# A change to a kernel

A Trainium2 kernel in Tile. Each change is traced through the code before it is run; then its result is given, and at the end why.

## The inputs

From the reference program:

~~~python
kernel_name = 'mk_recurrent_d2_jaxref_r8_4446d7'
~~~

The reference program's inputs, by name, type and shape:

~~~text
L0_attn_x: float32 [32, 256, 128]
L0_attn_Wq1: float32 [128, 128]
L0_attn_Wk1: float32 [128, 128]
L0_attn_Wq2: float32 [128, 128]
L0_attn_Wk2: float32 [128, 128]
L0_attn_Wv: float32 [128, 128]
L0_attn_Wout: float32 [128, 128]
L0_ffn_gate_w: float32 [128, 8]
L0_ffn_bias: float32 [8]
L0_ffn_up_w: float32 [8, 128, 512]
L0_ffn_up_b: float32 [8, 512]
L0_ffn_down_w: float32 [8, 512, 128]
L0_ffn_down_b: float32 [8, 128]
L0_ffn_sw_up: float32 [128, 512]
L0_ffn_sb_up: float32 [512]
L0_ffn_sw_down: float32 [512, 128]
L0_ffn_sb_down: float32 [128]
L1_attn_q_w: float32 [128, 128]
L1_attn_k_w: float32 [128, 128]
L1_attn_v_w: float32 [128, 128]
L1_attn_o_w: float32 [128, 128]
L1_attn_o_b: float32 [128]
L1_attn_unity_scale: float32 []
L1_ffn_wg: float32 [128, 8]
L1_ffn_w1: float32 [8, 128, 512]
L1_ffn_b1: float32 [8, 512]
L1_ffn_w2: float32 [8, 512, 128]
L1_ffn_b2: float32 [8, 128]
~~~

## The kernel

This version passes the check below. Parts that the changes do not touch are left out, as marked.

~~~python
from contextlib import ExitStack
from itertools import chain
from types import SimpleNamespace
import concourse.bass as bass
import concourse.tile as tile
from concourse import mybir
from concourse.bass_utils import run_bass_kernel_spmd
from concourse.masks import make_identity, make_upper_triangular
from concourse._compat import with_exitstack
F32 = mybir.dt.float32
BF16 = mybir.dt.bfloat16
I32 = mybir.dt.int32
# ... lines 13 to 15 left out
PSUM = bass.MemoryType.PSUM
DRAM = bass.MemoryType.DRAM
P = 128
S = 256
NH = 16
D = 8
E = 8
NX = E + 1
FF = 512
NFC = FF // P
PT = 512
TT = PT // P
NK = 124
QB = 64
NQB = S // QB
# ... lines 31 to 36 left out
def bc(ap, axis, n):
    ap = ap.unsqueeze(axis)
    shape = list(ap.shape)
    shape[axis] = n
    return ap.to_broadcast(shape)
@with_exitstack
def model_kernel(ctx: ExitStack, tc: tile.TileContext, a: dict, out: bass.AP):
    nc = tc.nc
    B = a["x"].shape[0]
    T = B * S
    NT = T // P
    NP = T // PT
    NEARLY = NP // 2
    CAP = 2 * ((T + E - 1) // E)
# ... lines 51 to 54 left out
    const = ctx.enter_context(tc.tile_pool(name="const", bufs=1))
    dram = ctx.enter_context(tc.tile_pool(name="scratch", bufs=1, space=DRAM))
    NB = 2 * T // TB + E
    disp0 = dram.tile([NB * TB, P], F32, name="disp0")
    moe0 = dram.tile([NB * TB, P], F32, name="moe0")
    part = dram.tile([NP, P, 2, TT, P], F32, name="part")
    x1 = dram.tile([NP, P, TT, P], F32, name="x1")
    disp = dram.tile([E * CAP, P], F32, name="disp")
    moe = dram.tile([E * CAP, P], F32, name="moe")
    ident = const.tile([P, P], F32, name="ident")
    make_identity(nc, ident)
    identb = const.tile([P, P], BF16, name="identb")
    nc.vector.tensor_copy(identb, ident)
# ... lines 68 to 70 left out
    nc.gpsimd.iota(riota, [[-1, E]], base=E, channel_multiplier=0,
                   allow_small_or_imprecise_dtypes=True)
    hmask = const.tile([P, 4], F32, name="hmask")
    nc.sync.dma_start(hmask, a["hmask"])
    xn = const.tile([P, NT, P], F32, name="xn")
    logit = const.tile([P, NT, E], F32, name="logit")
    tri = const.tile([P, P], F32, name="tri")
    make_upper_triangular(nc, tri, val=1.0, diag=True)
# ... lines 79 to 91 left out
    def layernorm(pool, src, dst, n):
# ... lines 93 to 101 left out
        for i in range(n):
            nc.vector.tensor_scalar(dst[:, i, :], src[:, i, :], mv[:, i, 0:1], rs[:, i : i + 1],
                                    ALU.subtract, ALU.mult)
    def top2(pool, lg, n):
        ri = bc(riota, 1, n)
        found = []
        cur = lg
        for k in range(2):
# ... lines 110 to 112 left out
            nc.vector.tensor_tensor(eq, cur, bc(m, 2, E), ALU.is_equal)
            nc.vector.tensor_tensor(eq, eq, ri, ALU.mult)
# ... lines 115 to 117 left out
            nc.vector.tensor_tensor(oh, ri, bc(r, 2, E), ALU.is_equal)
            found.append((m, r, oh))
            if k == 0:
                rest = pool.tile([P, n, E], F32, tag="tkrest", name="tkrest")
                nc.vector.scalar_tensor_tensor(rest, oh, -OFF, lg, ALU.mult, ALU.add)
                cur = rest
        return found
    def counted(rp, pool, tag, oh0, oh1):
        NK2 = 2 * NT
        ohs = rp.tile([P, E, 2, NT], F32, name=f"{tag}ohs")
        for k, oh in enumerate((oh0, oh1)):
            nc.vector.tensor_copy(ohs[:, :, k, :], oh.rearrange("p n e -> p e n"))
        ohf = ohs.rearrange("p e k n -> p e (k n)")
        pst = pool(f"{tag}tot")
        for e in range(E):
            nc.tensor.matmul(pst[:NK2, e : e + 1], lhsT=ohf[:, e, :], rhs=ones[:, 0:1],
                             start=True, stop=True)
        tot = rp.tile([P, E], F32, name=f"{tag}tot")
        nc.vector.tensor_copy(tot[:NK2], pst[:NK2, :E])
        totb = rp.tile([P, E, P], F32, name=f"{tag}totb")
        nc.vector.tensor_copy(totb[:NK2], bc(tot[:NK2], 2, P))
        pos = []
        for i in range(2):
            ps = pool(f"{tag}pos").rearrange("p (e n) -> p e n", n=P)
            for e in range(4):
                o = ps[:, e, :NK2]
                nc.tensor.matmul(o, lhsT=tri, rhs=ohf[:, 4 * i + e, :], start=True, stop=False)
                nc.tensor.matmul(o, lhsT=totb[:NK2, 4 * i + e, :], rhs=stri[:NK2, :NK2],
                                 start=False, stop=True)
            pos.append(ps)
        return ohf, tot, pos
# ... lines 149 to 168 stand in the diff
        nc.scalar.dma_start(gw, a["gate_w"])
        nc.scalar.dma_start(gb, a["bias"].partition_broadcast(P))
        xs = []
        def load(p):
            x = wk.tile([P, TT, P], F32, tag="x", name="x", bufs=4)
            nc.sync.dma_start(x, xin[:, p * TT : (p + 1) * TT, :])
# ... lines 175 to 180 stand in the diff
        nc.scalar.dma_start(upb, a["sb_up"])
        nc.scalar.dma_start(dnb, a["sb_down"].partition_broadcast(P))
        nc.vector.tensor_scalar(dnb, dnb, 0.1, None, ALU.mult)
        vzs = []
        for n in range(2):
            vz = w0.tile([P, 2, NH, 32], F32, name=f"vz{n}")
            nc.gpsimd.memset(vz, 0.0)
            vzs.append(vz)
        zero = w0.tile([P, 256], F32, name="zero")
        nc.gpsimd.memset(zero, 0.0)
        def clear(rows):
            n, step = rows.shape[0], 256
            for i in range(0, n, step):
                m = min(step, n - i)
                nc.sync.dma_start(rows[i : i + m, :].rearrange("(p s) d -> p (s d)", p=P),
                                  zero[:, : m // P * P])
        def mm_tile(name):
            return ps_m.tile([P, 512], F32, tag="mm", name=name)
        def begin(p, x):
            t = slice(p * TT, (p + 1) * TT)
            layernorm(wk, x, xn[:, t, :], TT)
# ... lines 202 to 212 stand in the diff
        for p in range(NP):
            if p + 2 < NP:
                x.append(load(p + 2))
            if p == 1:
                clear(disp0)
            begin(p, x[p])
        nc.sync.dma_start(wqkvo, a["wqkvo"])
        nc.sync.dma_start(keymask, a["keymask"])
        nc.sync.dma_start(ob, a["o_b"].partition_broadcast(P))
        us = w0.tile([P, 1], F32, name="us")
        nc.sync.dma_start(us, a["unity"].partition_broadcast(P))
        nc.scalar.activation(us, us, AF.Sigmoid)
        nc.vector.tensor_scalar(us, us, D ** -0.5, None, ALU.mult)
        nc.vector.tensor_scalar(qscale, hmask, us, None, ALU.mult)
        with ExitStack() as cr:
            rp = cr.enter_context(tc.tile_pool(name="rp0", bufs=1))
            (_, _, oh0), (_, _, oh1) = top2(rp, logit, NT)
            ohf, tot, pos = counted(rp, mm_tile, "g", oh0, oh1)
            psn = mm_tile("psn")
            nc.tensor.matmul(psn[:, :E], lhsT=ones[: 2 * NT, :], rhs=tot[: 2 * NT], start=True, stop=True)
            NJ = T // TB
            starts = rp.tile([P, NJ], F32, name="starts")
            nc.gpsimd.iota(starts, [[TB, NJ]], base=0, channel_multiplier=0,
                           allow_small_or_imprecise_dtypes=True)
            more = rp.tile([P, E, NJ], F32, name="more")
            nc.vector.tensor_tensor(more, bc(psn[:, :E], 2, NJ), bc(starts, 1, E), ALU.is_gt)
            nb = rp.tile([P, E], F32, name="nb")
            nc.vector.tensor_reduce(nb, more, AX.X, ALU.add)
            ends = nb
            for d in (1, 2, 4):
                e2 = rp.tile([P, E], F32, name=f"ends{d}")
                nc.vector.tensor_copy(e2[:, :d], ends[:, :d])
                nc.vector.tensor_tensor(e2[:, d:], ends[:, d:], ends[:, : E - d], ALU.add)
                ends = e2
            base = rp.tile([P, E], F32, name="base")
            nc.vector.tensor_tensor(base, ends, nb, ALU.subtract)
            nc.vector.tensor_scalar(base, base, float(TB), -1.0, ALU.mult, ALU.add)
            own = rp.tile([P, E, 2 * NT], F32, name="own")
            for e in range(E):
                nc.vector.scalar_tensor_tensor(own[:, e, :], pos[e // 4][:, e % 4, : 2 * NT],
                                               base[:, e : e + 1], ohf[:, e, :], ALU.add, ALU.mult)
            slot = rp.tile([P, 2 * NT], F32, name="slot")
            nc.vector.tensor_reduce(slot, own.rearrange("p e n -> p n e"), AX.X, ALU.add)
            nc.vector.tensor_copy(slot0.rearrange("p k n -> p (k n)"), slot)
            blk = rp.tile([P, NB], F32, name="blk")
            nc.gpsimd.iota(blk, [[1, NB]], base=0, channel_multiplier=0,
                           allow_small_or_imprecise_dtypes=True)
            row = rp.tile([P, 1], F32, name="row")
            nc.gpsimd.iota(row, [[0, 1]], base=0, channel_multiplier=1,
                           allow_small_or_imprecise_dtypes=True)
            ex0 = rp.tile([P, NB], F32, name="ex0")
            nc.vector.tensor_scalar(ex0, blk, ends[:, 0:1], None, ALU.is_ge)
            for e in range(1, E - 1):
                nc.vector.scalar_tensor_tensor(ex0, blk, ends[:, e : e + 1], ex0, ALU.is_ge, ALU.add)
            nc.vector.tensor_scalar(ex0, ex0, float(P), row, ALU.mult, ALU.add)
# ... lines 268 to 270 left out
            for k, oh in enumerate((oh0, oh1)):
                nc.vector.tensor_tensor(oh, oh, sc, ALU.mult)
                nc.vector.tensor_reduce(gate0[:, k, :], oh, AX.X, ALU.add)
            den = rp.tile([P, NT], F32, name="den")
            nc.vector.tensor_tensor(den, gate0[:, 0, :], gate0[:, 1, :], ALU.add)
            nc.vector.tensor_scalar(den, den, 1e-6, None, ALU.add)
            nc.vector.reciprocal(den, den)
            nc.vector.tensor_scalar(den, den, 0.1, None, ALU.mult)
            nc.vector.tensor_tensor(gate0, gate0, bc(den, 1, 2), ALU.mult)
        ce = c0.enter_context(ExitStack())
        ek = ce.enter_context(tc.tile_pool(name="ek0", bufs=2))
        def dispatch():
            for n in range(NT):
                for k in range(2):
                    nc.gpsimd.indirect_dma_start(
                        out=disp0[:, :],
                        out_offset=bass.IndirectOffsetOnAxis(ap=slot0[:, k, n : n + 1], axis=0),
# ... lines 288 to 354 stand in the diff
            dn = mm_tile("dn").rearrange("p (i c) -> p i c", i=TT)
            for i in range(TT):
                for f in range(NFC):
                    nc.tensor.matmul(dn[:, i, :], lhsT=hs[:, f, i * P : (i + 1) * P],
                                     rhs=dnw[:, f, :], start=(f == 0), stop=(f == NFC - 1))
                if i < TT - 1:
# ... lines 361 to 391 stand in the diff
                out=wt, out_offset=None, in_=a["wexp"][:, :],
                in_offset=bass.IndirectOffsetOnAxis(ap=wrow[:, i : i + 1], axis=0),
            )
            xd = ek.tile([P, TB // P, P], F32, tag="xd", name="xd", bufs=4)
            nc.sync.dma_start(xd, disp0[i * TB : (i + 1) * TB, :].rearrange("(p s) d -> p s d", p=P))
            return wt, xd
        def experts():
            got = {i: fetch(i) for i in range(2)}
            last = None
            for i in range(NB + 1):
                if i < NB:
                    if i + 2 < NB:
                        got[i + 2] = fetch(i + 2)
                    wt, xd = got.pop(i)
                    pst = mm_tile("xdt")
                    for s in range(TB // P):
                        nc.tensor.transpose(pst[:, s * P : (s + 1) * P], xd[:, s, :], ident)
                    xdT = ek.tile([P, TB], F32, tag="xdT", name="xdT")
                    nc.vector.tensor_copy(xdT, pst[:, :TB])
                    yield
                    ha = ek.tile([P, NFC, TB], F32, tag="ha", name="ha", bufs=3)
                    for h in range(2):
                        psu = mm_tile("eup")
                        for f in (2 * h, 2 * h + 1):
                            pu = psu[:, (f % 2) * TB : (f % 2 + 1) * TB]
# ... lines 417 to 420 left out
                        yield
                if last is not None:
                    j, wl, hl = last
                    psd = mm_tile("edn")[:, :TB].rearrange("p (s c) -> p s c", s=TB // P)
# ... lines 425 to 430 left out
                    nc.vector.tensor_tensor(od, psd, bc(wl[:, NW - P : NW], 1, TB // P), ALU.add)
                    nc.sync.dma_start(moe0[j * TB : (j + 1) * TB, :].rearrange("(p s) d -> p s d", p=P), od)
                    yield
                if i < NB:
                    last = (i, wt, ha)
        def combine0(p):
            t = slice(p * TT, (p + 1) * TT)
            x = load(p)
            so = bk.tile([P, 2, TT, P], F32, tag="soin", name="soin")
            nc.sync.dma_start(so, part[p])
# ... lines 441 to 448 left out
            yield
            acc = so[:, 1]
            for i in range(TT):
                for k in range(2):
                    nc.vector.scalar_tensor_tensor(acc[:, i, :], rows[:, k, i, :],
                                                   gate0[:, k, p * TT + i : p * TT + i + 1],
                                                   acc[:, i, :], ALU.mult, ALU.add)
            mx = wk.tile([P, TT], F32, tag="mx", name="mx")
            nc.vector.tensor_reduce(mx, acc, AX.X, ALU.max, apply_absolute_value=True)
            nc.vector.tensor_scalar(mx, mx, 1e-6, None, ALU.add)
            nc.vector.reciprocal(mx, mx)
            yield
            nc.vector.tensor_tensor(acc, acc, bc(mx, 2, P), ALU.mult)
            nc.scalar.activation(acc, acc, AF.Silu)
            nc.gpsimd.tensor_tensor(acc, acc, so[:, 0], ALU.mult)
            nc.gpsimd.tensor_tensor(x, x, acc, ALU.add)
            nc.sync.dma_start(x1[p], x)
            yield
            layernorm(wk, x, xn[:, t, :], TT)
            yield
            pst1 = mm_tile("pst1")
            for i in range(TT):
                nc.tensor.transpose(pst1[:, i * P : (i + 1) * P], xn[:, p * TT + i, :], ident)
            xnT1 = wk.tile([P, PT], F32, tag="xnT1", name="xnT1")
            nc.scalar.copy(xnT1, pst1)
            yield
            psl = mm_tile("psl")
            pl = psl[:, : TT * E].rearrange("p (i e) -> p i e", e=E)
            for i in range(TT):
                nc.tensor.matmul(pl[:, i, :], lhsT=xnT1[:, i * P : (i + 1) * P], rhs=wg1,
                                 start=True, stop=True)
            nc.vector.tensor_copy(logit[:, t, :], pl)
            yield
# ... lines 482 to 493 stand in the diff
                    pass
                clear(disp)
            if p == 5 * NP // 8:
                for _ in blocks:
# ... lines 498 to 511 stand in the diff
                if n % 2:
# ... lines 513 to 519 stand in the diff
            for _ in combine0(p):
                pass
    res = ctx.enter_context(tc.tile_pool(name="res1", bufs=1))
    w1 = res.tile([P, E, FF], F32, name="w1")
    w2 = res.tile([P, E, NFC, P], F32, name="w2")
    b1 = res.tile([P, E, NFC], F32, name="b1")
    b2 = res.tile([P, E, P], F32, name="b2")
    nc.sync.dma_start(b1, a["b1"])
    nc.sync.dma_start(b2, a["b2"].partition_broadcast(P))
    for e in range(E):
        nc.sync.dma_start(w1[:, e, :], a["w1"][:, e, :])
        nc.sync.dma_start(w2[:, e], a["w2"][:, e])
    sres = res.tile([P, max(1, NEARLY) * TT, P], F32, name="sres")
    with ExitStack() as cr:
        rp = cr.enter_context(tc.tile_pool(name="rp", bufs=1))
        ps_r = cr.enter_context(tc.tile_pool(name="ps_r", bufs=3, space=PSUM))
        NK2 = 2 * NT
        (m0, r0, oh0), (_, r1, oh1) = top2(rp, logit, NT)
        rs = rp.tile([P, 2, NT], F32, name="rs")
        for k, r in enumerate((r0, r1)):
            nc.vector.tensor_copy(rs[:, k, :], r)
        ohf, _, pos = counted(rp, lambda name: ps_r.tile([P, 512], F32, tag="r", name=name),
                              "h", oh0, oh1)
        own = rp.tile([P, E, NK2], F32, name="own")
        for i in range(2):
            nc.vector.tensor_tensor(own[:, 4 * i : 4 * i + 4, :], pos[i][:, :, :NK2],
                                    ohf[:, 4 * i : 4 * i + 4, :], ALU.mult)
        loc = rp.tile([P, 2, NT], F32, name="loc")
        locf = loc.rearrange("p k n -> p (k n)")
        nc.vector.tensor_reduce(locf, own.rearrange("p e n -> p n e"), AX.X, ALU.add)
# ... lines 550 to 552 left out
        nc.vector.tensor_scalar(slot, rs, -float(CAP), float(E * CAP - 1), ALU.mult, ALU.add)
        nc.vector.tensor_scalar(loc, loc, float(CAP), None, ALU.min)
        nc.vector.tensor_tensor(slot, slot, loc, ALU.add)
        nc.vector.tensor_copy(gidx, slot)
        drop = rp.tile([P, 2, NT], F32, name="drop")
        nc.vector.tensor_scalar(drop, valid, -SKIP, SKIP, ALU.mult, ALU.add)
        nc.vector.tensor_tensor(slot, slot, drop, ALU.add)
        nc.vector.tensor_copy(sidx, slot)
        ex = rp.tile([P, NT, E], F32, name="ex")
        nc.vector.tensor_tensor(ex, logit, bc(m0, 2, E), ALU.subtract)
        nc.scalar.activation(ex, ex, AF.Exp)
        z = rp.tile([P, NT], F32, name="z")
        nc.vector.tensor_reduce(z, ex, AX.X, ALU.add)
        nc.vector.reciprocal(z, z)
        nc.vector.tensor_tensor(ex, ex, bc(z, 2, E), ALU.mult)
        for k, oh in enumerate((oh0, oh1)):
            nc.vector.tensor_tensor(oh, oh, ex, ALU.mult)
            nc.vector.tensor_reduce(gate[:, k, :], oh, AX.X, ALU.add)
        nc.vector.tensor_tensor(z, gate[:, 0, :], gate[:, 1, :], ALU.add)
        nc.vector.reciprocal(z, z)
        nc.vector.tensor_tensor(gate, gate, bc(z, 1, 2), ALU.mult)
        nc.vector.tensor_tensor(gate, gate, valid, ALU.mult)
    for k in range(2):
        for n in range(NT):
            nc.gpsimd.indirect_dma_start(
                out=disp[:, :],
                out_offset=bass.IndirectOffsetOnAxis(ap=sidx[:, k, n : n + 1], axis=0),
                in_=xn[:, n, :], in_offset=None,
                bounds_check=E * CAP - 1, oob_is_err=False,
            )
    class Attention:
        def __init__(self, c, name, pairs):
            self.ak = c.enter_context(tc.tile_pool(name=f"ak{name}", bufs=2))
            self.pa = c.enter_context(tc.tile_pool(name=f"pa{name}", bufs=2, space=PSUM))
            self.pa1 = c.enter_context(tc.tile_pool(name=f"pb{name}", bufs=1, space=PSUM))
            self.seqs = [(p, b, dst) for p, dst in pairs for b in range(2)]
            self.steps = self.all()
        def pm(self, name):
            return self.pa1.tile([P, 512], F32, tag="pm", name=name)
        def prepare(self, p, b):
            ak = self.ak
            t0 = p * TT + 2 * b
            pst = self.pm("apst")
            for i in range(2):
                nc.tensor.transpose(pst[:, i * P : (i + 1) * P], xn[:, t0 + i, :], ident)
            xT = ak.tile([P, S], F32, tag="axT", name="axT")
            nc.scalar.copy(xT, pst[:, :S])
            xk = ak.tile([P, NQB, NK], F32, tag="axk", name="axk")
            grp = xT.rearrange("p (n f) -> p n f", f=4)
            nc.vector.tensor_copy(xk[:, :, 0:QB], bc(grp[:, :, 0], 1, NQB))
            for i in range(NQB):
                nc.gpsimd.tensor_copy(xk[:, i, QB:NK].rearrange("p (n f) -> p n f", f=3),
                                      grp[:, GROUP0[i] : GROUP0[i] + 20, 1:4])
            yield
            psq = self.pm("apsq")
            nc.tensor.matmul(psq[:, :S], lhsT=wqkvo[:, 0, :], rhs=xT, start=True, stop=True)
            qm = ak.tile([P, 4, S], F32, tag="aqm", name="aqm")
            for j in range(4):
                nc.scalar.activation(qm[:, j, :], psq[:, :S], AF.Copy, scale=qscale[:, j : j + 1])
            yield
            psk = self.pm("apsk")
            nc.tensor.matmul(psk[:, : NQB * NK], lhsT=wqkvo[:, 1, :],
                             rhs=xk.rearrange("p i k -> p (i k)"), start=True, stop=True)
            kT = ak.tile([P, NQB, NK], F32, tag="akT", name="akT")
            nc.scalar.copy(kT.rearrange("p i k -> p (i k)"), psk[:, : NQB * NK])
            yield
            psv = self.pm("apsv")
            for i in range(NQB):
                nc.tensor.matmul(psv[:NK, i * P : (i + 1) * P], lhsT=xk[:, i, :], rhs=wqkvo[:, 2, :],
                                 start=True, stop=True)
            va = ak.tile([P, NQB, NH, D + 1], F32, tag="ava", name="ava")
            nc.gpsimd.memset(va[:NK, :, :, D : D + 1], 1.0)
            for i in range(NQB):
                nc.vector.tensor_copy(va[:NK, i, :, 0:D],
                                      psv[:NK, i * P : (i + 1) * P].rearrange("k (h d) -> k h d", d=D))
            self.ready = qm, kT, va
        def scores(self, qm, kT, st, g, pr):
            views = []
            for w in range(2):
                sc = self.pa.tile([P, 512], F32, tag="psc", name="apsc", bufs=4)[:, : 4 * NK]
                nc.tensor.matmul(sc, lhsT=identb, rhs=keymask[:, st].rearrange("p j k -> p (j k)"),
                                 start=True, stop=False)
                views.append(sc)
            for u in range(2):
                i = 2 * st + u
                for j in range(4):
                    for w in range(2):
                        r = slice(32 * (g + w), 32 * (g + w) + 32)
                        nc.tensor.matmul(views[w][u * QB : (u + 1) * QB, j * NK : (j + 1) * NK],
                                         lhsT=qm[r, j, i * QB : (i + 1) * QB], rhs=kT[r, i, :],
                                         start=False, stop=(j == 3))
            for w in range(2):
                sv = views[w].rearrange("p (j k) -> p j k", j=4)
                to = pr[:, 4 * (g + w) : 4 * (g + w) + 4, :]
                mx = self.ak.tile([P, 4], F32, tag="amx", name="amx", bufs=4)
                nc.vector.tensor_reduce(mx, sv, AX.X, ALU.max)
                nc.vector.tensor_tensor(to, sv, bc(mx, 2, NK), ALU.subtract)
                nc.scalar.activation(to, to, AF.Exp)
        def values(self, va, st, g, pr, avv):
            psT = self.pa.tile([P, 4, P], F32, tag="psT", name="apsT")
            for j in range(4):
                nc.tensor.transpose(psT[:NK, j, :], pr[:, 4 * g + j, :], ident)
            pT = self.ak.tile([P, 4, P], F32, tag="apT", name="apT", bufs=3)
            nc.scalar.copy(pT[:NK], psT[:NK])
            yield
            for j in range(4):
                h = 4 * g + j
                for u in range(2):
                    nc.tensor.matmul(avv[u * QB : (u + 1) * QB, h, :],
                                     lhsT=pT[:NK, j, u * QB : (u + 1) * QB],
                                     rhs=va[:NK, 2 * st + u, h, :], start=True, stop=True)
        def project(self, avv, dst):
            ak = self.ak
            rd = ak.tile([P, NH], F32, tag="ard", name="ard")
            nc.vector.reciprocal(rd, avv[:, :, D])
            o = ak.tile([P, P], F32, tag="ao", name="ao")
            nc.vector.tensor_tensor(o.rearrange("p (h d) -> p h d", d=D), avv[:, :, 0:D],
                                    bc(rd, 2, D), ALU.mult)
            yield
            pso = self.pm("apso")
            nc.tensor.transpose(pso[:, :P], o, ident)
            oT = ak.tile([P, P], F32, tag="aoT", name="aoT")
            nc.scalar.copy(oT, pso[:, :P])
            yield
            psf = self.pm("apsf")
            nc.tensor.matmul(psf[:, :P], lhsT=oT, rhs=wqkvo[:, 3, :], start=True, stop=True)
            nc.vector.tensor_tensor(dst, psf[:, :P], ob, ALU.add)
        def stack_values(self, va, st, pr, dst):
            av = self.pa1.tile([P, 512], F32, tag="pav", name="apav")
            avv = av[:, : NH * (D + 1)].rearrange("p (h d) -> p h d", d=D + 1)
            for g in range(4):
                yield from self.values(va, st, g, pr, avv)
            yield from self.project(avv, dst)
        def all(self):
            for _ in self.prepare(*self.seqs[0][:2]):
                pass
            last = iter(())
            for n, (p, b, dst) in enumerate(self.seqs):
                qm, kT, va = self.ready
                if dst is None:
                    dst = self.late[p]
                ahead = iter(())
                for st in range(2):
                    pr = self.ak.tile([P, NH, NK], F32, tag="apr", name="apr")
                    if st and n + 1 < len(self.seqs):
                        ahead = self.prepare(*self.seqs[n + 1][:2])
                    for g in (0, 2):
                        self.scores(qm, kT, st, g, pr)
                        for _ in range(3):
                            next(last, None)
                            next(ahead, None)
                    for _ in last:
                        next(ahead, None)
                    for _ in ahead:
                        pass
                    last = self.stack_values(va, st, pr, dst[:, 2 * b + st, :])
                    yield
            for _ in last:
                pass
    if NEARLY:
        with ExitStack() as ca:
            pairs = [(p, sres[:, p * TT : (p + 1) * TT, :]) for p in range(NEARLY)]
            for _ in Attention(ca, "a", pairs).steps:
                pass
    with ExitStack() as cm:
        mk = cm.enter_context(tc.tile_pool(name="mk", bufs=2))
        pm = cm.enter_context(tc.tile_pool(name="pm", bufs=2, space=PSUM))
        def up(e, row):
            xd = mk.tile([P, NS, P], F32, tag="xd", name="xd", bufs=4)
            nc.sync.dma_start(xd, disp[row : row + MT, :].rearrange("(p s) d -> p s d", p=P))
            pst = pm.tile([P, 512], F32, tag="mt", name="mpst")
            for s in range(NS):
                nc.tensor.transpose(pst[:, s * P : (s + 1) * P], xd[:, s, :], ident)
            xdT = mk.tile([P, MT], F32, tag="xdT", name="xdT")
            nc.vector.tensor_copy(xdT, pst[:, :MT])
            yield
            hd = mk.tile([P, NFC, MT], F32, tag="hd", name="hd")
            for f in range(NFC):
                psu = pm.tile([P, 512], F32, tag="mu", name="mpsu", bufs=3)
                nc.tensor.matmul(psu[:, :MT], lhsT=w1[:, e, f * P : (f + 1) * P], rhs=xdT,
                                 start=True, stop=True)
                if f % 2:
                    nc.vector.tensor_scalar(hd[:, f, :], psu[:, :MT], b1[:, e, f : f + 1], 0.0,
                                            ALU.add, ALU.max)
                else:
                    nc.scalar.activation(hd[:, f, :], psu[:, :MT], AF.Relu, bias=b1[:, e, f : f + 1])
            yield hd
        def down(e, row, hd):
# ... lines 741 to 745 left out
            od = mk.tile([P, NS, P], F32, tag="od", name="od", bufs=3)
            nc.vector.tensor_tensor(od, psd[:, :NS, :], bc(b2[:, e, :], 1, NS), ALU.add)
# ... lines 748 to 750 left out
        next(ups[0])
        last = None
        for n, r in enumerate(rows):
            hd = next(ups[n])
            if n + 1 < len(rows):
                next(ups[n + 1])
            if last is not None:
                down(*last)
            last = (*r, hd)
        down(*last)
    with ExitStack() as cb:
        bk = cb.enter_context(tc.tile_pool(name="bk", bufs=3))
        def combine(p, s):
# ... lines 764 to 775 left out
            for i in range(TT):
                n = p * TT + i
                nc.vector.tensor_scalar(y[:, i, :], rows[:, 0, i, :], gate[:, 0, n : n + 1], None, ALU.mult)
                nc.vector.scalar_tensor_tensor(y[:, i, :], rows[:, 1, i, :], gate[:, 1, n : n + 1],
                                               y[:, i, :], ALU.mult, ALU.add)
            nc.scalar.activation(y, y, AF.Silu)
            nc.vector.tensor_tensor(y, y, s, ALU.mult)
            nc.vector.tensor_tensor(y, y, x, ALU.add)
            nc.sync.dma_start(outv[:, p * TT : (p + 1) * TT, :], y)
        late = range(NEARLY, NP)
        att = Attention(cb, "b", [(p, None) for p in late])
        att.late = {}
        steps = att.steps
        early = list(range(NEARLY))
        held = None
        for p in late:
            att.late[p] = bk.tile([P, TT, P], F32, tag="s1", name="s1")
            for _ in range(4):
                next(steps)
            if early:
                q = early.pop(0)
                combine(q, sres[:, q * TT : (q + 1) * TT, :])
            if held is not None:
                combine(held, att.late[held])
            held = p
        for _ in steps:
            pass
        combine(held, att.late[held])
def _layout(i):
    import ml_dtypes
    import numpy as np
    def own(v):
        return np.ascontiguousarray(v)
    f32 = np.float32
# ... lines 810 to 826 stand in the diff
        keys = np.concatenate([
            np.arange(0, S, 4),
            (4 * (GROUP0[b] + np.arange(20))[:, None] + np.arange(1, 4)[None, :]).ravel(),
        ])
        query = b * QB + np.arange(QB)
        allowed = (keys[None, :] % 4 == 0) | (np.abs(query[:, None] - keys[None, :]) <= 8)
        u = b % 2
        keymask[b // 2, u * QB : (u + 1) * QB] = np.where(allowed, 0.0, -OFF)[:, None, :]
    wexp = np.concatenate([
        np.asarray(i[F0 + "up_w"]),
        np.asarray(i[F0 + "down_w"]).reshape(E, NFC, P, P).transpose(0, 2, 1, 3).reshape(E, P, NFC * P),
        np.asarray(i[F0 + "up_b"]).reshape(E, NFC, P).transpose(0, 2, 1),
        np.broadcast_to(np.asarray(i[F0 + "down_b"])[:, None, :], (E, P, P)),
    ], 2).reshape(E * P, NW)
    return {
# ... lines 842 to 848 stand in the diff
        "wexp": own(wexp),
        "sw_up": own(i[F0 + "sw_up"]),
        "sw_down": own(np.asarray(i[F0 + "sw_down"]).reshape(NFC, P, P).transpose(1, 0, 2)),
        "sb_up": own(np.asarray(i[F0 + "sb_up"]).reshape(NFC, P).T),
        "sb_down": own(i[F0 + "sb_down"]),
        "wqkvo": own(np.stack([np.asarray(i[L1 + n]) for n in ("q_w", "k_w", "v_w", "o_w")], 1)),
        "o_b": own(i[L1 + "o_b"]),
        "unity": own(np.asarray(i[L1 + "unity_scale"]).reshape(1)),
        "keymask": own(keymask.transpose(1, 0, 2, 3)).astype(ml_dtypes.bfloat16),
        "wg1": own(i[F1 + "wg"]),
        "w1": own(np.asarray(i[F1 + "w1"]).transpose(1, 0, 2)),
        "b1": own(np.asarray(i[F1 + "b1"]).reshape(E, NFC, P).transpose(2, 0, 1)),
        "w2": own(np.asarray(i[F1 + "w2"]).reshape(E, NFC, P, P).transpose(2, 0, 1, 3)),
        "b2": own(i[F1 + "b2"]),
# ... lines 863 to 875 left out
~~~

## The check

Each version is built for the chip and then run in the instruction-level simulator with its race detector on. The run must end, and the outputs must be finite and agree with the reference within bounds. A version can fail by a data race, a semaphore race, a deadlock, NaN or inf, wrong values, a read of memory that it has not written, or a refusal by the build. The simulator fills memory that was never written with NaN and refuses most reads of bytes that still belong to an earlier tile. Tile gives a tile its slot at its first write; tiles of one tag take their slots in the order in which the code first writes them, while other ready work may be reordered; a deadlock over slots is found when the kernel is built.

## Change 1, to the kernel above

~~~diff
--- before.py
+++ after.py
@@ -149,20 +149,21 @@
     with ExitStack() as c0:
         w0 = c0.enter_context(tc.tile_pool(name="w0", bufs=1))
         wk = c0.enter_context(tc.tile_pool(name="wk0", bufs=2))
-        hk = c0.enter_context(tc.tile_pool(name="hk0", bufs=3))
-        ps_s = c0.enter_context(tc.tile_pool(name="ps_s", bufs=2, space=PSUM))
+        ps_t = c0.enter_context(tc.tile_pool(name="ps_t", bufs=2, space=PSUM))
+        ps_p = c0.enter_context(tc.tile_pool(name="ps_p", bufs=2, space=PSUM))
         ps_m = c0.enter_context(tc.tile_pool(name="ps_m", bufs=3, space=PSUM))
         ps_1 = c0.enter_context(tc.tile_pool(name="ps_1", bufs=1, space=PSUM))
-        wproj = w0.tile([P, NX, P], F32, name="wproj")
+        wproj = w0.tile([P, 5, P], F32, name="wproj")
         wout = w0.tile([P, P], F32, name="wout")
-        cs = w0.tile([P, 2, S], F32, name="cs")
+        cs = w0.tile([P, 2, 2, D], F32, name="cs")
         gw = w0.tile([P, E], F32, name="gw")
         gb = w0.tile([P, E], F32, name="gb")
         upw = w0.tile([P, FF], F32, name="upw")
         dnw = w0.tile([P, NFC, P], F32, name="dnw")
         upb = w0.tile([P, NFC], F32, name="upb")
         dnb = w0.tile([P, P], F32, name="dnb")
-        xnT = w0.tile([P, NP, PT], F32, name="xnT")
+        smask = w0.tile([P, NH // 2, 2, 32], F32, name="smask")
+        dmask = w0.tile([P, P], F32, name="dmask")
         gate0 = w0.tile([P, 2, NT], F32, name="gate0")
         slot0 = w0.tile([P, 2, NT], I32, name="slot0")
         wrow = w0.tile([P, NB], I32, name="wrow")
@@ -175,6 +176,8 @@
             return x
         nc.scalar.dma_start(wproj, a["wproj"])
         nc.scalar.dma_start(cs, a["cs"])
+        nc.scalar.dma_start(smask, a["smask"])
+        nc.vector.tensor_scalar(dmask, tri, 1.0 / (D * D), None, ALU.mult)
         nc.scalar.dma_start(wout, a["wout"])
         nc.scalar.dma_start(upw, a["sw_up"])
         nc.scalar.dma_start(dnw, a["sw_down"])
@@ -202,11 +205,12 @@
             pst = mm_tile("pst")
             for i in range(TT):
                 nc.tensor.transpose(pst[:, i * P : (i + 1) * P], xn[:, p * TT + i, :], ident)
-            nc.scalar.copy(xnT[:, p, :], pst)
+            xnT = wk.tile([P, PT], F32, tag="xnT", name="xnT")
+            nc.scalar.copy(xnT, pst)
             psg = mm_tile("psg")
             pg = psg[:, : TT * E].rearrange("p (i e) -> p i e", e=E)
             for i in range(TT):
-                nc.tensor.matmul(pg[:, i, :], lhsT=xnT[:, p, i * P : (i + 1) * P], rhs=gw,
+                nc.tensor.matmul(pg[:, i, :], lhsT=xnT[:, i * P : (i + 1) * P], rhs=gw,
                                  start=True, stop=True)
             nc.vector.tensor_tensor(logit[:, t, :], pg, bc(gb, 1, TT), ALU.add)
         x = [load(p) for p in range(2)]
@@ -288,67 +292,100 @@
                         in_=xn[:, n, :], in_offset=None,
                     )
                     yield
-        def project(xT, vz):
-            rot = []
-            for t in range(4):
-                psp = mm_tile("psp")
-                for u in range(2):
-                    nc.tensor.matmul(psp[:, u * S : (u + 1) * S], lhsT=wproj[:, 2 * t + u, :],
-                                     rhs=xT, start=True, stop=True)
-                tu = wk.tile([P, 2, S], F32, tag="tu", name="tu")
-                nc.vector.tensor_tensor(tu, psp.rearrange("p (u s) -> p u s", u=2), cs, ALU.mult)
-                r = wk.tile([P, S], F32, tag=f"rot{t}", name=f"rot{t}")
-                nc.gpsimd.tensor_tensor(r, tu[:, 0, :], tu[:, 1, :], ALU.add)
-                if t % 2 == 0:
-                    qm = wk.tile([P, 4, S], F32, tag=f"qm{t}", name=f"qm{t}")
-                    for j in range(4):
-                        nc.vector.tensor_scalar(qm[:, j, :], r, hmask[:, j : j + 1], None, ALU.mult)
-                    r = qm
-                rot.append(r)
+        def prepare(b, seq):
+            p, t0 = b // 2, 2 * b
+            if b % 2 == 0:
+                pst = mm_tile("pxt")
+                for i in range(TT):
+                    nc.tensor.transpose(pst[:, i * P : (i + 1) * P], xn[:, t0 + i, :], ident)
+                xT = wk.tile([P, PT], F32, tag="xT", name="xT")
+                nc.scalar.copy(xT, pst)
+                xTs[p] = xT
+            xT = xTs[p]
+            yield
             psv = mm_tile("psv")
-            for i in range(2):
-                nc.tensor.matmul(psv[:, i * P : (i + 1) * P], lhsT=xT[:, i * P : (i + 1) * P],
-                                 rhs=wproj[:, E, :], start=True, stop=True)
+            cols = [slice((b % 2) * S + c * P, (b % 2) * S + (c + 1) * P) for c in range(2)]
+            for c in range(2):
+                nc.tensor.matmul(psv[:, c * P : (c + 1) * P], lhsT=xT[:, cols[c]], rhs=wproj[:, 4, :],
+                                 start=True, stop=True)
+            v = wk.tile([P, P], F32, tag="v", name="v")
+            nc.scalar.copy(v, psv[:, :P])
             pv = psv[:, : 2 * P].rearrange("p (i g j d) -> p i g j d", i=2, g=4, j=4)
+            vz = vzs[b % 2]
             vv = vz.rearrange("p i (g j) (k d) -> p i g j k d", g=4, k=4)
             for j in range(4):
-                for i in range(2):
-                    nc.scalar.copy(vv[:, i, :, j, j, :], pv[:, i, :, j, :])
-            return (*rot, vz)
-        def pattern(q1, k1, q2, k2, g, j):
-            sps = [[ps_s.tile([P, 512], F32, tag=f"s{n}", name=f"s{n}") for n in range(2)]
-                   for _ in range(2)]
-            for n, (q, k) in enumerate(((q1, k1), (q2, k2))):
-                for cut, keys, queries in ((slice(0, S), slice(0, P), slice(0, S)),
-                                           (slice(S, S + P), slice(P, S), slice(P, S))):
-                    for w in range(2):
-                        r = slice(32 * (g + w), 32 * (g + w) + 32)
-                        nc.tensor.matmul(sps[w][n][:, cut], lhsT=k[r, keys], rhs=q[r, j, queries],
-                                         start=True, stop=True)
-            pats = []
+                nc.scalar.copy(vv[:, :, :, j, j, :], pv[:, :, :, j, :])
+            seq.vz, seq.feat = vz, []
+            yield
+            for c in range(2):
+                psp = mm_tile("psp")
+                nc.tensor.matmul(psp, lhsT=xT[:, cols[c]],
+                                 rhs=wproj[:, 0:4, :].rearrange("p t c -> p (t c)"),
+                                 start=True, stop=True)
+                tu = wk.tile([P, 2, 4 * P], F32, tag="tu", name="tu")
+                for u in range(2):
+                    nc.vector.tensor_tensor(tu[:, u].rearrange("p (g d) -> p g d", d=D),
+                                            psp.rearrange("p (g d) -> p g d", d=D),
+                                            bc(cs[:, u, c, :], 1, 4 * NH), ALU.mult)
+                yield
+                r = wk.tile([P, 4, NH, D], F32, tag="rot", name="rot")
+                rv = r.rearrange("p t h (u d) -> p (t h) u d", u=2)
+                tv = tu.rearrange("p n (g u d) -> p n g u d", u=2, d=D // 2)
+                for u in range(2):
+                    nc.vector.tensor_tensor(rv[:, :, u, :], tv[:, 0, :, u, :], tv[:, 1, :, 1 - u, :],
+                                            ALU.add)
+                f = wk.tile([P, 2, NH * D * D], F32, tag="feat", name="feat", bufs=3)
+                for n, eng in ((1, nc.gpsimd), (0, nc.vector)):
+                    eng.tensor_tensor(f[:, n].rearrange("p (h i j) -> p h i j", i=D, j=D),
+                                      bc(r[:, n], 3, D), bc(r[:, 2 + n], 2, D), ALU.mult)
+                seq.feat.append(f)
+                yield
+            pss = mm_tile("pss").rearrange("p (m w c) -> p m w c", w=2, c=32)
+            v4 = v.rearrange("p (w g c) -> p g w c", w=2, g=2)
+            for m in range(NH // 2):
+                nc.tensor.matmul(pss[:, m], lhsT=seq.feat[0][:, 1, m * P : (m + 1) * P],
+                                 rhs=v4[:, m // 4], start=True, stop=True)
+            seq.state = wk.tile([P, NH // 2, 2, 32], F32, tag="state", name="state")
+            nc.vector.tensor_tensor(seq.state, pss, smask, ALU.mult)
+            yield
+        def turn(seq, m):
+            pst = ps_t.tile([P, 512], F32, tag="t", name="ptr").rearrange("p (n c) -> p n c", n=4)
+            for n in range(2):
+                for c in range(2):
+                    nc.tensor.transpose(pst[:, 2 * n + c], seq.feat[c][:, n, m * P : (m + 1) * P], ident)
+            qk = wk.tile([P, 4, P], F32, tag="qk", name="qk", bufs=3)
+            nc.scalar.copy(qk, pst)
+            return qk
+        def pattern(qk):
+            psp = ps_p.tile([P, 512], F32, tag="p", name="ppt").rearrange("p (n c) -> p n c", n=4)
+            for c in range(2):
+                for w in range(2):
+                    r = slice(64 * w, 64 * w + 64)
+                    nc.tensor.matmul(psp[:, 2 * c + w], lhsT=qk[r, 2 + c], rhs=qk[r, c],
+                                     start=True, stop=True)
+            pat = wk.tile([P, 4, P], F32, tag="pat", name="pat", bufs=4)
+            nc.vector.tensor_tensor(pat, psp, bc(dmask, 1, 4), ALU.mult)
+            return pat
+        def values(y, seq, ms, done):
+            first = ms[0] == 0
+            last = ms[1] == NH // 2 - 1
             for w in range(2):
-                ss = hk.tile([P, 3, P], F32, tag="ss", name="ss")
-                nc.scalar.activation(ss.rearrange("p i c -> p (i c)"), sps[w][0][:, : 3 * P],
-                                     AF.Copy, scale=1.0 / (D * D))
-                nc.gpsimd.affine_select(ss[:, 0:3:2, :], ss[:, 0:3:2, :], [[0, 2], [1, P]],
-                                        ALU.is_ge, 0.0, base=0, channel_multiplier=-1)
-                pat = hk.tile([P, 3, P], F32, tag="pat", name="pat")
-                nc.vector.tensor_tensor(pat, sps[w][1][:, : 3 * P].rearrange("p (i c) -> p i c", i=3),
-                                        ss, ALU.mult)
-                pats.append((4 * (g + w) + j, pat))
-            return pats
-        def values(y, vz, pats):
-            for i, cut in ((0, slice(0, S)), (1, slice(P, S))):
-                for h, pat in pats:
-                    g, j = h // 4, h % 4
-                    nc.tensor.matmul(y[32 * g : 32 * g + 32, cut], lhsT=vz[:, i, h, :],
-                                     rhs=pat[:, 2 * i : 2 + i, :].rearrange("p i c -> p (i c)"),
-                                     start=(j == 0 and i == 0), stop=(j == 3 and i == 1))
+                for m in ms:
+                    g = 2 * w + m // 4
+                    nc.tensor.matmul(y[32 * g : 32 * g + 32, P:S], lhsT=seq.state[64 * w : 64 * w + 64, m, w],
+                                     rhs=done[m][0][64 * w : 64 * w + 64, 1], start=first, stop=False)
+            for c in range(2):
+                for w in range(2):
+                    for m in ms:
+                        g = 2 * w + m // 4
+                        nc.tensor.matmul(y[32 * g : 32 * g + 32, c * P : (c + 1) * P],
+                                         lhsT=seq.vz[:, c, m + 8 * w, :], rhs=done[m][1][:, 2 * c + w],
+                                         start=first and c == 0, stop=last)
         def shared(p, so):
             hs = wk.tile([P, NFC, PT], F32, tag="hs", name="hs")
             for f in range(NFC):
                 psu = mm_tile("psu")
-                nc.tensor.matmul(psu, lhsT=upw[:, f * P : (f + 1) * P], rhs=xnT[:, p, :],
+                nc.tensor.matmul(psu, lhsT=upw[:, f * P : (f + 1) * P], rhs=xTs[p],
                                  start=True, stop=True)
                 nc.scalar.activation(hs[:, f, :], psu, AF.Gelu, bias=upb[:, f : f + 1])
                 yield
@@ -361,31 +398,61 @@
                     yield
             nc.vector.scalar_tensor_tensor(so[:, 1], dn, 0.1, bc(dnb, 1, TT), ALU.mult, ALU.add)
             yield
-        def attention0(p, so):
-            parts = [project(xnT[:, p, 0:S], vzs[0]), None]
-            yield
-            for b in range(2):
-                q1, k1, q2, k2, v = parts[b]
-                y = ps_1.tile([P, S], F32, tag="y", name="y")
-                last = None
-                for n in range(8):
-                    pats = pattern(q1, k1, q2, k2, 2 * (n // 4), n % 4)
+        def outward(b, y):
+            p = b // 2
+            yT = wk.tile([P, S], F32, tag="yT", name="yT")
+            nc.scalar.copy(yT, y)
+            yield
+            pso = mm_tile("pso")
+            for i in range(2):
+                nc.tensor.matmul(pso[:, i * P : (i + 1) * P], lhsT=yT[:, i * P : (i + 1) * P],
+                                 rhs=wout, start=True, stop=True)
+            nc.scalar.copy(sos[p][:, 0, 2 * (b % 2) : 2 * (b % 2) + 2, :],
+                           pso[:, : 2 * P].rearrange("p (i c) -> p i c", i=2))
+            if b % 2:
+                nc.sync.dma_start(part[p], sos[p])
+            yield
+        def attention0():
+            order = (0, 4, 1, 5, 2, 6, 3, 7)
+            seqs = [SimpleNamespace() for _ in range(B)]
+            for _ in prepare(0, seqs[0]):
+                pass
+            ahead = turn(seqs[0], 0)
+            owed = []
+            tail = iter(())
+            for b in range(B):
+                seq = seqs[b]
+                nxt = prepare(b + 1, seqs[b + 1]) if b + 1 < B else iter(())
+                y = None
+                done = {}
+                for n, m in enumerate(order):
+                    qk = ahead
+                    if n < 7:
+                        ahead = turn(seq, order[n + 1])
+                    elif b + 1 < B:
+                        for _ in nxt:
+                            pass
+                        ahead = turn(seqs[b + 1], 0)
+                    done[m] = (qk, pattern(qk))
+                    next(nxt, None)
+                    if n % 2 == 0 and owed:
+                        owed.pop()()
+                    else:
+                        next(tail, None)
+                    if n % 2:
+                        if n == 1:
+                            y = ps_1.tile([P, S], F32, tag="y", name="y")
+                        def pay(y=y, seq=seq, ms=order[n - 1 : n + 1], done=done, b=b, end=(n == 7)):
+                            nonlocal tail
+                            values(y, seq, ms, done)
+                            if end:
+                                tail = outward(b, y)
+                                next(tail)
+                        owed.append(pay)
                     yield
-                    if last is not None:
-                        values(y, v, last)
-                    last = pats
-                    if n == 5 and b == 0:
-                        parts[1] = project(xnT[:, p, S : 2 * S], vzs[1])
-                values(y, v, last)
-                yT = wk.tile([P, S], F32, tag="yT", name="yT")
-                nc.scalar.copy(yT, y)
-                yield
-                pso = mm_tile("pso")
-                for i in range(2):
-                    nc.tensor.matmul(pso[:, i * P : (i + 1) * P], lhsT=yT[:, i * P : (i + 1) * P],
-                                     rhs=wout, start=True, stop=True)
-                nc.scalar.copy(so[:, 0, 2 * b : 2 * b + 2, :],
-                               pso[:, : 2 * P].rearrange("p (i c) -> p i c", i=2))
+            owed.pop()()
+            for _ in tail:
+                pass
         def fetch(i):
             wt = ek.tile([P, NW], F32, tag="wt", name="wt", bufs=3)
             nc.gpsimd.indirect_dma_start(
@@ -482,12 +549,15 @@
         def some(g, n):
             for _ in range(n):
                 next(g, None)
+        xTs, sos = {}, {}
         rows_out = dispatch()
         blocks = experts()
+        steps = attention0()
         done = 0
         waiting = iter(())
         for p in range(NP):
             so = wk.tile([P, 2, TT, P], F32, tag="so", name="so")
+            sos[p] = so
             sh = shared(p, so)
             if p == NP // 4:
                 for _ in rows_out:
@@ -498,14 +568,15 @@
                     pass
                 ce.close()
                 bk = c0.enter_context(tc.tile_pool(name="bk0", bufs=2))
-            for n, _ in enumerate(attention0(p, so)):
+            for n in range(16):
+                next(steps)
                 if p < NP // 4:
                     some(rows_out, 2)
                 elif p < 5 * NP // 8:
                     some(blocks, 3)
                 else:
                     for _ in range(2):
-                        if next(waiting, True) and done < p:
+                        if next(waiting, True) and done < p - (n < 4):
                             waiting = combine0(done)
                             done += 1
                             next(waiting)
@@ -513,7 +584,8 @@
                     some(sh, 1)
             for _ in sh:
                 pass
-            nc.sync.dma_start(part[p], so)
+        for _ in steps:
+            pass
         for _ in waiting:
             pass
         for p in range(done, NP):
@@ -810,17 +882,19 @@
     L0, L1 = "L0_attn_", "L1_attn_"
     F0, F1 = "L0_ffn_", "L1_ffn_"
     feature = np.arange(P)
-    partner = feature // D * D + (feature % D + D // 2) % D
-    proj = []
-    for n in ("Wq1", "Wk1", "Wq2", "Wk2"):
-        w = np.asarray(i[L0 + n])
-        proj += [w.T, w[partner].T]
+    turned = (np.arange(NH).reshape(2, NH // 2).T.reshape(NH, 1) * D + np.arange(D)).ravel()
+    proj = [np.asarray(i[L0 + n])[turned].T for n in ("Wq1", "Wk1", "Wq2", "Wk2")]
     proj.append(np.asarray(i[L0 + "Wv"]).T)
     inv = (f32(1) / f32(10000.0) ** (np.arange(0, D, 2, dtype=f32) / f32(D))).astype(f32)
     angle = np.arange(S, dtype=f32)[:, None] * inv[None, :]
-    cos = np.cos(angle).astype(ml_dtypes.bfloat16).astype(f32)[:, feature % 4].T
-    sin = np.sin(angle).astype(ml_dtypes.bfloat16).astype(f32)[:, feature % 4].T
-    sin = np.where((feature % D < D // 2)[:, None], sin, -sin)
+    cos = np.cos(angle).astype(ml_dtypes.bfloat16).astype(f32)
+    sin = np.sin(angle).astype(ml_dtypes.bfloat16).astype(f32)
+    cs = np.stack([np.concatenate([cos, cos], 1), np.concatenate([-sin, sin], 1)])
+    cs = cs.reshape(2, 2, P, D).transpose(2, 0, 1, 3)
+    smask = np.zeros((P, NH // 2, 2, 32), f32)
+    for m in range(NH // 2):
+        for w in range(2):
+            smask[64 * w : 64 * w + 64, m, w, m % 4 * D : (m % 4 + 1) * D] = 1.0 / (D * D)
     hmask = (feature[:, None] // D % 4 == np.arange(4)[None, :]).astype(f32)
     keymask = np.zeros((NQB // 2, P, 4, NK), f32)
     for b in range(NQB):
@@ -842,7 +916,8 @@
         "x": own(i[L0 + "x"]),
         "wproj": own(np.stack(proj, 1)),
         "wout": own(np.asarray(i[L0 + "Wout"]).T),
-        "cs": own(np.stack([cos, sin], 1)),
+        "cs": own(cs),
+        "smask": smask,
         "hmask": hmask,
         "gate_w": own(i[F0 + "gate_w"]),
         "bias": own(i[F0 + "bias"]),
~~~

### Trace

1. The diff, hunk by hunk.
 - Pools: `hk` and `ps_s` go. `ps_t` and `ps_p` (PSUM, 2 each) come. `wproj` becomes [P,5,P] and `cs` [P,2,2,D]. `smask` and `dmask` are new, and the persistent `xnT` goes.
 - Loads: `smask` arrives by DMA and `dmask` is made from `tri`.
 - `begin`: `xnT` becomes a rotating tile.
 - `project`, `pattern` and `values` are replaced by `prepare`, `turn`, `pattern` and `values`: a feature map q1⊗q2, k1⊗k2, a chunk state, and accumulation into `y`.
 - `shared` reads `xTs[p]`.
 - `attention0` becomes one generator over all B sequences, with `owed`, `tail` and `outward`; `outward` stores `part[p]`.
 - Driver: 16 `next(steps)` per p, and a `combine0` guard of `p - (n < 4)`.
 - Host: permuted projection columns, new `cs`, new `smask`.

2. PSUM space. Before, `ps_s` had 2 tags × 2 slots, plus 3 + 1, which is 8 banks. After, 2 + 2 + 3 + 1 = 8 banks. It fits. The SBUF total cannot be formed, since several tiles are not printed; the removed `qm`, `rot` and `hk` tiles offset much of `feat` (3 × 8 KiB).

3. Host layout. `turned` lists heads 0,8,1,9,…, so position 2m+w is head m+8w. Feature block m of 128 then holds head m on rows 0–63 and head m+8 on rows 64–127. `values` reads `seq.vz[:, c, m + 8 * w, :]` and writes quadrant `g = 2 * w + m // 4`, which is (m+8w)//4. The indices agree.

4. Rotation. The old code added x[d+4]·sin for d<4 and −x[d−4]·sin for d≥4. The new `cs` holds [-sin, sin], and `tv[:, 1, :, 1 - u, :]` swaps halves: u=0 takes x[d+4]·sin, u=1 takes −x[d−4]·sin. This is the same rotation. `r[:,0..3]` is q1,k1,q2,k2, and `bc(r[:, n], 3, D)` times `bc(r[:, 2 + n], 2, D)` gives q1⊗q2 and k1⊗k2, whose dot product is the product of the two scores.

5. Generator counts. The `yield` in `attention0` stands at the level of `if n % 2`, so there are 8 per sequence and 16 per p, matching `range(16)`. `prepare(2p)` runs during sequence 2p−1, or at the first `next(steps)` for p=0, so `xTs[p]` exists before `shared(p)` reads it. `xT` of p+2 comes in p+1, after `sh` of p is drained, so two slots suffice.

6. Can `combine0(p-1)` read `part[p-1]` before its store is issued? The last pair of b=2p−1 is appended to `owed` at n=7, paid at n=0 of the next sequence with the first `next(tail)`, and at n=1 `next(tail, None)` reaches `nc.sync.dma_start(part[p], sos[p])`. The guard `done < p - (n < 4)` holds it back until n=4. The store comes first in code, and Tile tracks the dependency.

7. Do the slots of `feat` (3) and `qk` (3) deadlock? In sequence b, `prepare(b+1)` writes its second `feat` at n=5, needing the slot of b's first, last read by `turn(seq, order[7])` at n=6. That turn needs the `ps_t` slot of turn 5, whose copy needs the `qk` slot of item 2, freed by `values` of items 2 and 3 at n=4. None of these needs the waiting `feat`. Likewise `qk` 7 is first written at n=6, before `values(4,5)` frees a slot; that call needs only items 4 and 5 and their `pat` tiles. Other ready work may be reordered past a tile that awaits a slot, so no cycle is found.

8. State. `pss[:, m]` is [P,2,32], and 8 × 64 = 512 columns fill one bank. Each m is a lone start/stop group, so clearing bits harms no finished data. `smask` keeps rows 64w..64w+63 and columns (m%4)·8..+8 with 1/64. `v` holds chunk 0 only, as a prefix state for chunk 1 requires.

9. `pattern` row tiles. `qk[r, 2 + c]` with r at 0–63 and 64–127 gives two 64-row tiles, and both write all 128 partitions of one `psp` bank at columns `2 * c + w`. The Trainium skill's PSUM page says that two TensorE writes from different row tiles of one tiling mode into one bank × quadrant raise a collision on the chip, and queue order does not cover that. The old code gave each w its own `sps[w][n]`. This is a real hazard. Whether the simulator's detector models overlap between two matmuls of one queue is not shown by the printed lines, so it stays possible.

10. `values` for the first pair, ms=(0,4), with `first` true. For each w and m, the state matmul writes `y[32g.., P:S]` with `start=first`, that is True. The quadrants are g=0,1,2,3, one each. Columns 128–255 hold the state part with bits set. Do later starts leave these bits alone? Next comes c=0: `y[.., 0:P]` with `start=first and c == 0`, True, on all four quadrants. `y` is 256 fp32 columns, 1 KiB, in one bank.

11. The PSUM page states that a first matmul clears the written bits of the whole 2 KiB bank over the quadrants it writes, not only of its own columns. So the c=0 start clears the bits of columns 128–255 in each quadrant; the data stays. Then c=1 writes `y[.., P:S]` with start False. The bits there are clear, so it overwrites, and the state part for m=0 and m=4 (heads 0, 4, 8, 12) is gone.

12. A middle pair, ms=(1,5): no starts, bits set everywhere, so the state part adds. The last pair, (3,7), does likewise. The loss is therefore exactly four of 16 heads, second half of each sequence: those queries lose all contributions of keys 0–127. The old `values` had its one start cover columns 0:S, and its second cut accumulated.

13. Reach of the loss. `outward` copies `y` through `wout` into `so[:, 0]`. `combine0` multiplies it by the activated expert sum and adds it to x, then normalises and computes the logits for the later top-2 routing. The numbers stay finite, since the overwritten columns hold real matmul results. Routing may flip as well.

14. Weighing. The cleared bits of step 11 hold on every schedule, because the matmuls run in issue order on TensorE, and the simulator follows the written bits. The row-tile collision of step 9 is possible but depends on the detector. The forecast is finite but wrong values; remaining doubt is whether the lost heads are small enough for the bounds, or whether the bank conflict is reported first.

Verdict before the run: it gives wrong values (chance of passing: 12 in 100).

### Result

The version failed with a data race.

~~~text
PsumBankConflict: PSUM bank conflict (core 0): PE WRITE(ppt_943) and the earlier PE WRITE(ppt_943) both use PSUM bank 2, partitions 0-31, and nothing orders them: the earlier instruction is PE instruction #184 and engine PE is only synchronized with PE instructions through #179. PSUM collision: two Tensor Engine matmuls from different row tiles (stationary operands at SBUF partitions 0 and 64, tiling mode 64x128) write the same PSUM bank quadrant (partitions 0-127 and 0-127) without ordering. The PE array runs different row tiles of one tiling mode concurrently; on trn2 this is NRT error 1004 (PSUM_COLLISION) at 4 or more fp32 columns per matmul and silently wrong sums at 1-2 columns.
Prior Instruction I-944 :  PE Matmult wait:S[Activation_49]>=47 out=[dt.float32@ppt_943_set:[[512, 128], [1, 128]]] in=[dt.float32@qk_934_set:[[512, 64], [1, 128]], dt.float32@qk_934_set+256:[[512, 64], [1, 128]]] start_tensor_calc=True stop_tensor_calc=True tile_size=(64, 128) tile_position=(0, 0) 
Current Instruction I-945 :  PE Matmult out=[dt.float32@ppt_943_set+128:[[512, 128], [1, 128]]] in=[dt.float32@qk_934_set+32768:[[512, 64], [1, 128]], dt.float32@qk_934_set+33024:[[512, 64], [1, 128]]] start_tensor_calc=True stop_tensor_calc=True tile_size=(64, 128) tile_position=(64, 0) 
~~~

## Trying a fix

Step 9 found it: I-944 (rows 0-63) and I-945 (rows 64-127) both write bank 2 through `ppt_943`. A repair must give each `w` its own bank; the pool's two slots suffice. Steps 10-12's lost state, hidden behind this, needs the `c == 0` start in `values` removed.

~~~diff
--- before.py
+++ after.py
@@ -358,12 +358,12 @@
             return qk
         def pattern(qk):
-            psp = ps_p.tile([P, 512], F32, tag="p", name="ppt").rearrange("p (n c) -> p n c", n=4)
-            for c in range(2):
-                for w in range(2):
-                    r = slice(64 * w, 64 * w + 64)
-                    nc.tensor.matmul(psp[:, 2 * c + w], lhsT=qk[r, 2 + c], rhs=qk[r, c],
+            pat = wk.tile([P, 4, P], F32, tag="pat", name="pat", bufs=4)
+            for w in range(2):
+                r = slice(64 * w, 64 * w + 64)
+                psp = ps_p.tile([P, 512], F32, tag="p", name="ppt")[:, : 2 * P].rearrange("p (c n) -> p c n", c=2)
+                for c in range(2):
+                    nc.tensor.matmul(psp[:, c, :], lhsT=qk[r, 2 + c], rhs=qk[r, c],
                                      start=True, stop=True)
-            pat = wk.tile([P, 4, P], F32, tag="pat", name="pat", bufs=4)
-            nc.vector.tensor_tensor(pat, psp, bc(dmask, 1, 4), ALU.mult)
+                nc.vector.tensor_tensor(pat[:, w : w + 3 : 2, :], psp, bc(dmask, 1, 2), ALU.mult)
             return pat
         def values(y, seq, ms, done):
@@ -381,5 +381,5 @@
                         nc.tensor.matmul(y[32 * g : 32 * g + 32, c * P : (c + 1) * P],
                                          lhsT=seq.vz[:, c, m + 8 * w, :], rhs=done[m][1][:, 2 * c + w],
-                                         start=first and c == 0, stop=last)
+                                         start=False, stop=last and c == 1)
         def shared(p, so):
             hs = wk.tile([P, NFC, PT], F32, tag="hs", name="hs")
~~~

Each `w` now fills its own bank, and a reused slot waits for the vector read, so no two row tiles meet unordered. PSUM stays at 8 banks. In `y` the state matmul alone starts each quadrant; `c == 0` finds clear bits and overwrites, `c == 1` adds. The state's own row tiles write different quadrants. The risks are slot order with two slots per pattern, and a check on starts or on mixed tile modes; neither seems likely. Chance of passing: 80 in 100.

The patched version passed the check.

The pass confirms that a bank for each `w` removes the reported conflict, and it leaves the outputs within bounds. The patch cures both faults, though it was not run on a chip. A bank for each `w` is not the only repair, as the try has it: a wait between the writes of the two row tiles would also meet the rule. No run tested the start flags or the `stop` hunk alone. Each pattern now takes both `ps_p` slots, so the next one waits for this one's vector reads, and one vector multiply became two. The feature map and the chunk state stay.

## Why change 1 failed

The PSUM page's rule decides the case: software must order different row tiles of one tiling mode that write one bank × quadrant, and disjoint columns do not help. Before the change, `sps[w][n]` gave each `w` its own tile.

For `y`, the rule is one start per bank × quadrant, on the first matmul issued there. Before, that start covered all of `0:S`.

A chip would be harmed: the PSUM page measures error 1004 at 4 or more fp32 columns, and here there are 128.

The trace in hindsight. Step 9 found the exact fault, then left it "possible" because the detector's behaviour was not shown by the printed lines. Step 14 accordingly ranked it below the lost state. The check runs a race detector, and the four matmuls in `pattern` have nothing between them. Issue order on TensorE, on which step 14 rightly rests the cleared bits, does not stop two row tiles from running concurrently. `pattern` also comes before any `values`, so the conflict is reported first.

Steps 10 to 12 describe a second fault, which was not run on its own. Their reasoning agrees with the PSUM page. The patched version does not have it: the state matmul's start clears the bank in each quadrant, and no later matmul into `y` of that sequence starts again. The state matmuls use two row tiles as well, but these write different quadrants (g = 0, 1 against 2, 3), so they needed no change.

To carry over. Rank such a conflict ahead of wrong values that only the final comparison can show.
